# A change to a kernel

A Trainium2 kernel in raw Bass. Each change is traced through the code before it is run; then its result is given, and at the end why.

## The inputs

From the reference program:

~~~python
kernel_name = 'mk_flamingo_gated_d2_seqx_r8_4b876e'
~~~

The reference program's inputs, by name, type and shape:

~~~text
x: float32 [16, 128, 128]
ctx_1024: float32 [16, 77, 128]
g_xattn: float32 [2]
g_ffn: float32 [2]
L0_xattn_W: float32 [128, 128]
L0_xattn_b: float32 [128]
L0_ffn_input_ids: int32 [2, 64]
L0_ffn_gate_w: float32 [16, 128]
L0_ffn_gate_b: float32 [16]
L0_ffn_w13: float32 [16, 128, 128]
L0_ffn_w2: float32 [16, 128, 64]
L0_ffn_w13_s: float32 [128, 128]
L0_ffn_w2_s: float32 [128, 64]
L1_xattn_Wq: float32 [128, 128]
L1_xattn_bq: float32 [128]
L1_xattn_Wk: float32 [128, 128]
L1_xattn_bk: float32 [128]
L1_xattn_Wv: float32 [128, 128]
L1_xattn_bv: float32 [128]
L1_xattn_Wo: float32 [128, 128]
L1_xattn_bo: float32 [128]
L1_ffn_router_w: float32 [8, 128]
L1_ffn_up_proj: float32 [8, 128, 256]
L1_ffn_down_proj: float32 [8, 128, 128]
~~~

## The kernel

This version passes the check below. Parts that the changes do not touch are left out, as marked.

~~~python
from contextlib import ExitStack
import concourse.bass as bass
from concourse import mybir
F32 = mybir.dt.float32
F32R = mybir.dt.float32r
ALU = mybir.AluOpType
ACT = mybir.ActivationFunctionType
AX = mybir.AxisListType.X
P = 128
NB = 16
S = 77
GB = 4
NG = NB // GB
GT = GB * P
GS = GB * S
NH, HD = 16, 8
# ... lines 17 to 43 stand in the diff
    def __init__(self, name, phase, experts, topk, units, shared, scale, x_base, lo_base, route_base):
        self.name, self.phase, self.E, self.K = name, phase, experts, topk
        self.units, self.shared, self.scale = units, shared, scale
        self.H = units + shared
        self.W = experts + 8 - topk
        self.x_base, self.lo_base, self.route_base = x_base, lo_base, route_base
def flamingo(nc, x, ctx, g_xattn, g_ffn, w0, b0, gate_w, gate_b, w13, w2, w13_s, w2_s,
             wq, bq, wk, bk, wv, bv, wo, bo, router_w, up, down, ident, vs_seed, out):
    with ExitStack() as stack:
        at = [16512]
        def sb(name, shape, dt=F32, offset=None):
            size = 4
            for n in shape[1:]:
                size *= n
            if offset is None:
                offset = at[0]
                at[0] += -(-size // 32) * 32
            place[name] = offset
            return nc.alloc_sbuf_tensor_at(name, shape, dt, offset=offset)
        place = {}
        def psum(name, shape=(P, 512)):
            return stack.enter_context(nc.psum_tensor(name, list(shape), F32))
        def sem(name):
            return stack.enter_context(nc.semaphore(name))
        X = sb("X", [P, NB * P])
        xh = sb("xh", [P, 2 * GT], F32R)
        xl = sb("xl", [P, 2 * GT], F32R)
        xf = sb("xf", [P, GT], F32, place["xl"])
        w2raw = sb("w2raw", [P, NB * 64 + 128], F32, place["xh"])
        KS = sb("KS", [P, NB * HK], F32R)
        VS = sb("VS", [P, NB, NC * VW])
        WBH = sb("WBH", [P, 17 * P], F32R)
        WBL = sb("WBL", [P, 17 * P], F32R)
        UPH = sb("UPH", [P, 8 * 2 * P], F32R, place["WBH"])
        UPL = sb("UPL", [P, 8 * 2 * P], F32R, place["WBL"])
        W2T = sb("W2T", [P, 9, P])
        sg = sb("sg", [P, 2, GT])
        hb = sb("hb", [P, 2, GT])
        hs = sb("hs", [64, GT])
        w13raw = sb("w13raw", [P, 17 * P], F32, place["sg"])
# ... lines 84 to 89 stand in the diff
        downw = sb("downw", [P, 8, P], F32, place["cT"])
        MT = sb("MT", [P, NB * S + 48])
        pt = sb("pt", [P, NC * P], F32, place["MT"])
        Vn = sb("Vn", [P, NB, P])
        bctx = sb("bctx", [1, NB * S])
# ... lines 95 to 101 stand in the diff
        xn = sb("xn", [P, GT])
        wraw = sb("wraw", [P, 4, P], F32, place["xn"])
        WX = sb("WX", [P, 3, P])
        WQH = sb("WQH", [P, P], F32R)
        WQL = sb("WQL", [P, P], F32R)
        W0 = sb("W0", [P, P])
        graw = sb("graw", [24, P])
        GWH = sb("GWH", [P, 24], F32R)
        GWL = sb("GWL", [P, 24], F32R)
        kf = sb("kf", [P, GS], F32, place["sg"])
        kh = sb("kh", [P, GS], F32R, place["sg"] + 1 * 1280)
        kl = sb("kl", [P, GS], F32R, place["sg"] + 2 * 1280)
        PA = sb("PA", [P, GS], F32, place["sg"] + 3 * 1280)
# ... lines 115 to 122 stand in the diff
        mask4 = sb("mask4", [P, HG])
        ones = sb("ones", [1, P])
        cols = sb("cols", [P, 4])
        tg = sb("tg", [P, 4])
        mhalf = sb("mhalf", [P, GB])
        st = sb("st", [P, GB, 6])
        mv = sb("mv", [P, GB, 2])
        ve = sb("ve", [P, GB])
        rstd = sb("rstd", [P, GB])
# ... lines 132 to 138 stand in the diff
        valsB = sb("valsB", [P, GB, 20])
        valsD = sb("valsD", [P, GB, 14])
        repB = sb("repB", [P, GB, 20])
        repD = sb("repD", [P, GB, 14])
        top = sb("top", [P, GB, 8])
        keepB = sb("keepB", [P, GB, 8])
        keepD = sb("keepD", [P, GB, 8])
# ... lines 146 to 148 left out
        assert at[0] <= 229344, at[0]
        bank = [psum(f"bank{i}") for i in range(5)]
        Ybank = psum("Ybank", (P, 2 * 512))
        Tb = psum("Tb")
        Gb, Ub, Cb = bank[0:2], bank[2:4], bank[4]
        in_id, in_ctx, in_x, in_small, in_w = map(sem, ("in_id", "in_ctx", "in_x", "in_small", "in_w"))
        in_w13, in_w2, in_up, in_seed, in_vs = map(sem, ("in_w13", "in_w2", "in_up", "in_seed", "in_vs"))
        built = sem("built")
        d_set = sem("d_set")
        tg_rdy = sem("tg_rdy")
        su_mm, su_a, su_d = map(sem, ("su_mm", "su_a", "su_d"))
        stats, aggr, var_rdy, rstd_rdy, xn_rdy, xnT, xh_rdy, xl_rdy, x_done = map(sem, (
            "stats", "aggr", "var_rdy", "rstd_rdy", "xn_rdy", "xnT", "xh_rdy", "xl_rdy", "x_done"))
        a_sc, a_max, a_sub, a_exp, a_ptr, a_ptc, a_sum, a_rec, a_r, a_pv = map(sem, (
            "a_sc", "a_max", "a_sub", "a_exp", "a_ptr", "a_ptc", "a_sum", "a_rec", "a_r", "a_pv"))
        v_mm, v_done, k_mm, k_f, k_h, k_l, rk_mm, kr_done, ks_done = map(sem, (
            "v_mm", "v_done", "k_mm", "k_f", "k_h", "k_l", "rk_mm", "kr_done", "ks_done"))
        route = {n: sem("route_" + n) for n in (
            "mm", "act", "lgT", "exp", "mx", "sub", "score", "vals", "top", "keep", "rep", "msk", "w", "sum", "rec",
# ... lines 168 to 176 stand in the diff
        mD = Moe("D", 3, 8, 2, 8, 0, 1.0, 8, 8, 4)
        for m in (mB, mD):
            m.g_done, m.u_done = sem(m.name + "_gate"), sem(m.name + "_up")
            m.c_done, m.dn = sem(m.name + "_spread"), sem(m.name + "_down")
            m.s_done, m.t2 = sem(m.name + "_silu"), sem(m.name + "_gated")
            m.h_done = sem(m.name + "_hidden")
            m.us_done, m.ss_done = sem(m.name + "_s_up"), sem(m.name + "_s_silu")
        mB.wh, mB.wl, mB.wd, mB.sel, mB.vals, mB.rep, mB.keep = WBH, WBL, W2T, selB, valsB, repB, keepB
        mD.wh, mD.wl, mD.wd, mD.sel, mD.vals, mD.rep, mD.keep = UPH, UPL, downw, selD, valsD, repD, keepD
        mB.gcol, mB.ucol = (lambda k: k * P), (lambda k: (8 + k) * P)
        mD.gcol, mD.ucol = (lambda k: 2 * k * P), (lambda k: (2 * k + 1) * P)
        mB.gw, mD.gw = 0, 16
        mB.crow, mD.crow = 96, 0
        mB.spread = lambda k: selB[96:P, 2 * k:2 * k + 2, :].rearrange("p e i -> p (e i)")
        mD.spread = lambda k: selD[:, k:k + 1].to_broadcast([16, P])
        mB.tg, mD.tg = 2, 3
        passed = {e: sem(f"passed_{n}") for e, n in (
            (nc.vector, "dve"), (nc.tensor, "pe"), (nc.gpsimd, "pool"))}
        def wait_apart(eng, semaphore, value):
            eng.wait_ge(semaphore, value)
            eng.sem_inc(passed[eng], 1)
        def slot(g):
            return (g % 2) * GT
        pieces = value_pieces()
        block = stack.enter_context(nc.Block())
        @block.sync
        def _(sp):
            sp.dma_start(I[:], ident).then_inc(in_id, 16)
            sp.dma_start(CN[0:S, :, :], ctx.rearrange("b s d -> s b d")).then_inc(in_ctx, 16)
            for g in range(NG):
                sp.dma_start(X[:, g * GT:(g + 1) * GT].rearrange("p (b d) -> p b d", b=GB),
                             x[g * GB:(g + 1) * GB].rearrange("b t d -> t b d")).then_inc(in_x, 16)
            sp.dma_start(w2raw[:, 0:NB * 64].rearrange("p (e i) -> p e i", e=16),
# ... lines 210 to 221 stand in the diff
            sp.wait_ge(rk_mm, START + NG * NHG)
# ... lines 223 to 228 stand in the diff
                             X[:, g * GT:(g + 1) * GT].rearrange("p (b d) -> p b d", b=GB)).then_inc(stored, 16)
            sp.wait_ge(stored, 16 * NG)
        @block.gpsimd
        def _(pool):
            nc.gpsimd.memset(mhalf[:], -0.5)
            nc.gpsimd.memset(valsB[:], LOW)
            nc.gpsimd.memset(valsD[:], LOW)
            nc.gpsimd.memset(keepB[:], LOW)
            nc.gpsimd.memset(keepD[:], LOW)
# ... lines 238 to 243 stand in the diff
            def spread_keys(g):
                for s in range(NHG):
                    keys = kr[:, s, bass.ds(g * GS, GS)].rearrange("p (b k) -> p b k", b=GB)
                    dst = KS[:, bass.ds(g * (GB * HK), GB * HK)].rearrange(
                        "p (b s h k) -> p b s h k", b=GB, s=NHG, h=HG)[:, :, s]
                    for h in range(HG):
                        nc.gpsimd.tensor_tensor(dst[:, :, h], keys,
                                                mask4[:, h:h + 1].unsqueeze(2).to_broadcast([P, GB, S]),
                                                ALU.mult).then_inc(ks_done, 1)
            pool.wait_ge(built, 1)
            with pool.Fori(0, NG + 1) as g:
                inv_std(g + 1)
            pool.wait_ge(d_set, 1)
            pool.wait_ge(kr_done, START + NG * NHG)
# ... lines 258 to 269 stand in the diff
                wait_apart(pool, xn_rdy, 2 * NG + g + 1)
# ... lines 271 to 286 stand in the diff
            for g in range(NG):
                for b in range(GB):
                    i = tr(bank[g][:, b * S:(b + 1) * S], CN[0:S, g * GB + b, :], I[0:S, 0:S])
                i.then_inc(su_mm, 1)
            pe.wait_ge(in_w, 16 * 6)
            for n in range(4):
                i = tr(bank[4][:, n * P:(n + 1) * P], wraw[:, n, :], I[:])
            i.then_inc(su_mm, 1)
            i = tr(Tb[:, 0:24], graw[:], I[0:24, 0:24])
            i.then_inc(su_mm, 1)
            pe.wait_ge(in_small, 16 * 10)
            for g in range(NG):
                pe.wait_ge(su_a, g + 1)
                mm(bank[g][:, 0:GS], W0[:], cT[:, g * GS:(g + 1) * GS], start=True, stop=True).then_inc(su_mm, 1)
            for g in range(NG):
# ... lines 302 to 305 left out
                mm(Tb[0:1, 0:GS], cols[:, 0:1], cT[:, g * GS:(g + 1) * GS], start=True, stop=True).then_inc(su_mm, 1)
            pe.wait_ge(in_w13, 16 * 6)
            for n in range(5):
                bk = bank[n % 4] if n < 4 else bank[4]
                pe.wait_ge(su_a, 7 + n if n < 4 else 10)
                for j in range(4 * n, min(17, 4 * n + 4)):
                    i = tr(bk[:, j % 4 * P:j % 4 * P + P], w13raw[:, j * P:(j + 1) * P], I[:])
                i.then_inc(su_mm, 1)
            pe.wait_ge(in_w2, 16 * 3)
            for n in range(3):
                pe.wait_ge(su_a, 11 + n)
                pe.wait_ge(su_d, 7 + n)
                for j in range(4 * n, min(9, 4 * n + 4)):
                    i = tr(bank[n][:, j % 4 * P:j % 4 * P + P], w2raw[:, j * P:(j + 1) * P], I[:])
                i.then_inc(su_mm, 1)
            for g in range(NG):
                pe.wait_ge(su_a, 16 + min(g, 2))
                pe.wait_ge(su_d, 11)
                for t in range(GB):
                    b = g * GB + t
                    i = mm(bank[g][0:S, t * P:(t + 1) * P], cT[:, b * S:(b + 1) * S], WX[:, 1, :], start=True, stop=True)
                i.then_inc(v_mm, 1)
            pe.wait_ge(v_done, NG)
            def norm_T(n):
                pe.wait_ge(xn_rdy, n)
                for t in range(GB):
                    i = tr(Tb[:, t * P:(t + 1) * P], xn[:, t * P:(t + 1) * P], I[:])
                i.then_inc(xnT, 1)
            bS, bT, bO = bank[0], bank[1], Ybank[:, 0:GT]
            def a_scores(g):
                pe.wait_ge(xh_rdy, g + 1)
                pe.wait_ge(a_sub, START + g)
# ... lines 338 to 344 left out
            def a_keys(g):
                pe.wait_ge(kr_done, START + NHG * g)
                mm(bV[1][:, 0:GS], WX[:, 0, :], cT[:, bass.ds(g * GS, GS)], start=True, stop=True).then_inc(k_mm, 1)
            def a_repeat(g):
                pe.wait_ge(k_l, g + 1)
                for s in range(NHG):
                    mm(bV[s][:, 0:GS], RK[:, s, 2:6, :].rearrange("p a b -> p (a b)"), kh[:], start=True, stop=False)
                    mm(bV[s][:, 0:GS], RK[:, s, 0:4, :].rearrange("p a b -> p (a b)"), kl[:],
                       start=False, stop=True).then_inc(rk_mm, 1)
            def a_probs_T(g):
# ... lines 355 to 358 left out
                i.then_inc(a_ptr, 1)
            def a_mix(g):
                pe.wait_ge(a_ptc, START + g + 1)
                pe.wait_ge(x_done, START + g)
# ... lines 363 to 365 left out
                i.then_inc(a_pv, 1)
# ... lines 367 to 389 left out
            def m_spread(m, g, k):
                pe.wait_ge(m.h_done, START + m.H * g + k)
                if k == 0:
                    pe.wait_ge(route["rdy"], m.route_base + g + 1)
                mm(Cb[:], m.spread(k), ct[m.crow:m.crow + 2 * m.E, :], start=True, stop=True).then_inc(m.c_done, 1)
            def m_down(m, g, k):
                wait_apart(pe, m.h_done, START + m.H * g + k + 1)
                if k == 0:
                    pe.wait_ge(x_done, START + m.x_base + g - 1)
# ... lines 399 to 403 left out
                i.then_inc(m.dn, 1)
            def m_logits(m, g):
# ... lines 406 to 408 left out
                i.then_inc(route["mm"], 1)
# ... lines 410 to 414 left out
            def m_route_T(m, g):
# ... lines 416 to 418 left out
                i.then_inc(route["tr"], 1)
            def m_body(m, g, nxt):
                more = nxt is not None and nxt[1] is m
                m_spread(m, g, 0)
                for k in range(m.units):
# ... lines 424 to 429 left out
                    elif m.shared:
                        pe.wait_ge(m.h_done, START + m.H * g + m.units)
# ... lines 432 to 439 left out
                    if nxt is not None and nxt[1] is not None and k == m.units - 2:
                        m_route_T(nxt[1], nxt[2])
                if m.shared:
                    m_down(m, g, m.units)
            m = mB
            pe.wait_ge(kr_done, START + NG * NHG)
# ... lines 446 to 450 left out
            with pe.Fori(0, NG - 1) as g:
                m_body(m, g, (NG + g + 2, m, g + 1))
            m_body(m, NG - 1, (2 * NG + 1, None, 0))
            bS3 = [bank[0], bank[1], bank[2], bank[0]]
            bR = bank[3]
            bP = [bank[4], Ybank[:, 0:GT], bank[4]]
            bOut = Ybank[:, GT:2 * GT]
            def c_query(g):
                pe.wait_ge(xl_rdy, NG + g + 1)
                for n, (wp, xp) in enumerate(((WQH, xh), (WQH, xl), (WQL, xh))):
                    i = mm(Tb[:], wp[:], xp[:, bass.ds(slot(g), GT)], start=n == 0, stop=n == 2)
                i.then_inc(q_mm, 1)
            def c_repeat(g, s):
                if s == 0:
                    pe.wait_ge(q_l, g + 1)
                pe.wait_ge(qs_done, NHG * g + s)
                mm(Tb[:], RQ[:, s, 1:5, :].rearrange("p a b -> p (a b)"), qh[:], start=True, stop=False)
                mm(Tb[:], RQ[:, s, 0:4, :].rearrange("p a b -> p (a b)"), ql[:],
                   start=False, stop=True).then_inc(qs_mm, 1)
            def c_scores(g, t, s):
                n = GB * g + t
                if s == 0:
                    if t == 0:
                        pe.wait_ge(qs_done, NHG * g + NHG)
                    pe.wait_ge(c_sub, NHG * n)
                if s == 3:
                    pe.wait_ge(c_sub, NHG * n + 1)
                q = QS[:, s * GT + t * P:s * GT + (t + 1) * P]
                mm(bS3[s][:, 0:HG * S], q, KS[:, bass.ds(n * HK + s * HG * S, HG * S)],
                   start=True, stop=True).then_inc(c_sc, 1)
            need = [2, 4, 4]
            def c_transpose(g, t, r):
                n = GB * g + t
                pe.wait_ge(c_exp, NHG * n + need[r])
# ... lines 485 to 550 stand in the diff
            pe.wait_ge(in_up, 32)
            pe.wait_ge(c_fin, START + NB)
            m_up(m, 0, 0, ring=False)
            m_up(m, 0, 1, ring=False)
            with pe.Fori(0, NG - 1) as g:
                m_body(m, g, (3 * NG + g + 2, m, g + 1))
            m_body(m, NG - 1, None)
        @block.scalar
        def _(act):
            A = nc.scalar.activation
            for s in (kr_done, a_ptc, c_ev):
# ... lines 562 to 567 left out
            act.dma_start(cols[:, 0:1], b0.unsqueeze(1)).then_inc(in_small, 16)
            act.dma_start(cols[:, 1:2], bq.unsqueeze(1)).then_inc(in_small, 16)
            act.dma_start(cols[:, 2:3], bk.unsqueeze(1)).then_inc(in_small, 16)
            act.dma_start(cols[:, 3:4], bq.unsqueeze(1)).then_inc(in_small, 16)
            act.dma_start(tg[:, 0:2], g_xattn.partition_broadcast(P)).then_inc(in_small, 16)
            act.dma_start(tg[:, 2:4], g_ffn.partition_broadcast(P)).then_inc(in_small, 16)
# ... lines 574 to 577 left out
            for e in range(2):
                for u in range(2):
                    src = w13[e::2, 64 * u:64 * u + 64, :].rearrange("j i d -> i j d")
                    act.dma_start(raw[64 * e:64 * e + 64, u], src).then_inc(in_w13, 16)
# ... lines 582 to 584 left out
            A(tg[:], tg[:], ACT.Tanh).then_inc(tg_rdy, 1)
            A(cols[:, 1:2], cols[:, 1:2], ACT.Copy, scale=QSCALE).then_inc(tg_rdy, 1)
            for g in range(NG):
                act.wait_ge(su_mm, g + 1)
                A(cT[:, g * GS:(g + 1) * GS], bank[g][:, 0:GS], ACT.Copy).then_inc(su_a, 1)
            act.wait_ge(su_mm, 5)
            A(WQH[:], bank[4][:, 0:P], ACT.Copy).then_inc(su_a, 1)
            A(WX[:].rearrange("p a d -> p (a d)"), bank[4][:, P:4 * P], ACT.Copy).then_inc(su_a, 1)
            for g in range(NG):
                act.wait_ge(su_mm, 7 + g)
                A(MT[:, g * GS:(g + 1) * GS], bank[g][:, 0:GS], ACT.Copy).then_inc(su_a, 1)
            for n in range(5):
                act.wait_ge(su_mm, 15 + n)
                w = (min(17, 4 * n + 4) - 4 * n) * P
                A(WBH[:, 4 * n * P:4 * n * P + w], bank[n][:, 0:w], ACT.Copy).then_inc(su_a, 1)
            for n in range(3):
                act.wait_ge(su_mm, 20 + n)
                w = min(9, 4 * n + 4) - 4 * n
                A(W2T[:, 4 * n:4 * n + w, :].rearrange("p a d -> p (a d)"), bank[n][:, 0:w * P],
                  ACT.Copy).then_inc(su_a, 1)
            def norm_hi(n, dst):
                act.wait_ge(xnT, n)
                A(dst, Tb[:], ACT.Copy).then_inc(xh_rdy, 1)
            norm_hi(1, xf[:])
            def a_body(g, last):
                act.wait_ge(a_sub, START + g + 1)
                A(PA[:], PA[:], ACT.Exp).then_inc(a_exp, 1)
                act.wait_ge(k_mm, g + 1)
                A(kf[:], bank[3][:, 0:GS], ACT.Identity, bias=cols[:, 2:3]).then_inc(k_f, 1)
                act.wait_ge(k_f, g + 1)
                act.wait_ge(rk_mm, START + NHG * g)
                A(kh[:], kf[:], ACT.Copy).then_inc(k_h, 1)
                act.wait_ge(a_ptr, START + g + 1)
                act.wait_ge(a_pv, START + g)
                A(ptA[:], bank[1][0:S, :], ACT.Copy).then_inc(a_ptc, 1)
                norm_hi(g + 2, xh[:, 0:GT] if last else xf[:])
                for s in range(NHG):
                    act.wait_ge(rk_mm, START + NHG * g + s + 1)
                    src = [bank[2], bank[3], bank[4], Ybank[:, GT:2 * GT]][s]
                    A(kr[:, s, bass.ds(g * GS, GS)], src[:, 0:GS], ACT.Copy).then_inc(kr_done, 1)
# ... lines 625 to 627 left out
            def m_silu(m, g, k):
                act.wait_ge(m.g_done, m.units * g + k + 1)
                act.wait_ge(m.h_done, START + m.H * g + max(0, k - 1))
                A(sg[:, k % 2, :], Gb[k % 2][:], ACT.Silu).then_inc(m.s_done, 1)
            def m_route_act(m, g):
                act.wait_ge(route["mm"], m.route_base + g + 1)
                if m is mB:
                    A(lgT[0:m.E, :], Tb[0:m.E, :], ACT.Tanh, scale=0.5).then_inc(route["act"], 1)
                else:
                    A(lgT[0:m.E, :], Tb[0:m.E, :], ACT.Copy).then_inc(route["act"], 1)
            def m_route_exp(m, g):
                if m is mD:
                    act.wait_ge(route["sub"], g + 1)
                    A(score[:, :, 0:8], lgt[:, :, 0:8], ACT.Exp).then_inc(route["exp"], 1)
            def m_route_copy(m, g):
                act.wait_ge(route["tr"], m.route_base + g + 1)
                A(ct[m.crow:m.crow + 2 * m.E, :], Tb[0:2 * m.E, :], ACT.Copy).then_inc(route["rdy"], 1)
            def m_body(m, g, nxt):
                for k in range(m.units):
                    m_silu(m, g, k)
                    if nxt is not None and k == 2:
                        norm_hi(nxt[0], xh[:, bass.ds(slot(nxt[2]), GT)])
                    if nxt is not None and nxt[1] is not None and k == 4:
                        m_route_act(nxt[1], nxt[2])
                    if nxt is not None and nxt[1] is not None and k == 5:
                        m_route_exp(nxt[1], nxt[2])
                if m.shared:
                    act.wait_ge(m.us_done, g + 1)
                    act.wait_ge(m.dn, START + m.H * g)
                    A(hs[:], Cb[64:P, :], ACT.Silu).then_inc(m.ss_done, 1)
                if nxt is not None and nxt[1] is not None:
                    m_route_copy(nxt[1], nxt[2])
            m = mB
            m_route_act(m, 0)
            m_route_copy(m, 0)
            with act.Fori(0, NG - 1) as g:
                m_body(m, g, (NG + g + 2, m, g + 1))
            m_body(m, NG - 1, (2 * NG + 1, None, 0))
            def c_query(g):
                act.wait_ge(q_mm, g + 1)
                act.wait_ge(q_l, g)
                A(qf[:], Tb[:], ACT.Identity, bias=cols[:, 1:2], scale=QSCALE).then_inc(q_f, 1)
            def c_repeat(g, s):
                act.wait_ge(qs_mm, NHG * g + s + 1)
                A(QS[:, s * GT:(s + 1) * GT], Tb[:], ACT.Copy).then_inc(qs_done, 1)
            def c_exps(g, t, s):
                n = GB * g + t
                act.wait_ge(c_sub, NHG * n + s + 1)
                p = PX[:, t % 2, s * HG * S:(s + 1) * HG * S]
                A(p, p, ACT.Exp).then_inc(c_exp, 1)
            bPa = [bank[4], Ybank[:, 0:GT], bank[4]]
            def c_copy(g, t, r):
                n = GB * g + t
                act.wait_ge(c_tr, START + 3 * n + r + 1)
# ... lines 682 to 722 stand in the diff
                m_body(m, g, (3 * NG + g + 2, m, g + 1))
            m_body(m, NG - 1, None)
# ... lines 725 to 731 stand in the diff
            dve.wait_ge(in_small, 16 * 10)
            heads = I[:].rearrange("p (s r) -> p s r", s=NHG)
            for n in (2, 3):
                V.tensor_copy(RK[:, :, n, :], heads)
            for n in (3,):
                V.tensor_copy(RQ[:, :, n, :], heads)
            V.tensor_reduce(mask4[:], I[:].rearrange("p (t h d) -> p h t d", t=4, h=HG), mybir.AxisListType.XY, ALU.add)
            V.tensor_tensor(selB[96:P], I[96:P, 96:112].unsqueeze(2).to_broadcast([32, 16, 64]),
                            I[96:P, 112:P].unsqueeze(2).to_broadcast([32, 16, 64]), ALU.add)
            V.tensor_tensor(selD[:], I[0:16, 0:8], I[0:16, 8:16], ALU.add)
            V.tensor_copy(RQ[:, :, 1, :], heads).then_inc(d_set, 1)
            dve.wait_ge(tg_rdy, 1)
            V.tensor_scalar(tgbo[:], tgbo[:], tg[:, 1:2], None, ALU.mult).then_inc(d_set, 1)
            dve.wait_ge(su_a, 6)
            V.tensor_tensor(WQL[:], bank[4][:, 0:P], WQH[:].bitcast(F32), ALU.subtract).then_inc(su_d, 1)
# ... lines 747 to 753 left out
            for n in range(5):
# ... lines 755 to 757 left out
                V.tensor_tensor(WBL[:, c:c + w], bank[n][:, 0:w], WBH[:, c:c + w].bitcast(F32),
                                ALU.subtract).then_inc(su_d, 1)
            for g in range(NG):
                dve.wait_ge(v_mm, g + 1)
                V.tensor_tensor(Vn[0:S, g * GB:(g + 1) * GB, :], bank[g][0:S, :].rearrange("p (b d) -> p b d", b=GB),
                                bvr[0:S, :].unsqueeze(1).to_broadcast([S, GB, P]), ALU.add).then_inc(v_done, 1)
            def xt(g, t):
                return X[:, bass.ds(g * GT + t * P, P)]
            def norm_stats(n, g):
                for t in range(GB):
                    i = V.bn_stats(st[:, t, :], xt(g, t))
# ... lines 769 to 775 left out
            def norm_apply(n, g, first=False):
# ... lines 777 to 791 left out
            def a_body(g, nxt, last):
# ... lines 793 to 797 left out
                dve.wait_ge(a_ptr, START + g)
                V.tensor_tensor(pa, sc, amax[:].unsqueeze(2).to_broadcast([P, GB, S]), ALU.subtract).then_inc(a_sub, 1)
                if last:
                    dve.wait_ge(x_done, START + 1)
# ... lines 802 to 806 left out
                V.reciprocal(asum[:, 1, :], asum[:, 0, :]).then_inc(a_rec, 1)
# ... lines 808 to 810 left out
                V.tensor_scalar(asum[:, 2, :], asum[:, 1, :], tg[:, 0:1], None, ALU.mult).then_inc(a_r, 1)
                dve.wait_ge(a_r, g + 1)
                dve.wait_ge(a_pv, START + g + 1)
# ... lines 814 to 816 left out
                i.then_inc(x_done, 1)
# ... lines 818 to 821 left out
            def route_vals(m, g):
                n = m.route_base + g + 1
                if m is mB:
                    dve.wait_ge(route["lgT"], n)
                    V.tensor_scalar(score[:], Tb[:, 0:GB * 16].rearrange("p (t e) -> p t e", t=GB), 0.5, 0.5, ALU.mult, ALU.add).then_inc(route["score"], 1)
# ... lines 827 to 832 left out
            def route_sub(g):
                dve.wait_ge(route["lgT"], mD.route_base + g + 1)
# ... lines 835 to 851 left out
            def route_weights(m, g):
# ... lines 853 to 857 left out
                V.tensor_tensor(comb[:, :, 0:E], comb[:, :, 0:E], score[:, :, 0:E], ALU.mult).then_inc(route["w"], 1)
# ... lines 859 to 861 left out
                V.reciprocal(rsm[:, 1, :], rsm[:, 0, :]).then_inc(route["rec"], 1)
                dve.wait_ge(route["rec"], n)
                V.scalar_tensor_tensor(out=comb[:, :, 0:E], in0=comb[:, :, 0:E], scalar=m.scale,
                                       in1=rsm[:, 1, :].unsqueeze(2).to_broadcast([P, GB, E]),
                                       op0=ALU.mult, op1=ALU.mult).then_inc(route["comb"], 1)
# ... lines 867 to 871 left out
            def m_hidden(m, g, k):
                dve.wait_ge(m.s_done, m.units * g + k + 1)
                dve.wait_ge(m.u_done, m.units * g + k + 1)
                V.tensor_tensor(sg[:, k % 2, :], sg[:, k % 2, :], Ub[k % 2][:], ALU.mult).then_inc(m.t2, 1)
                dve.wait_ge(m.t2, m.units * g + k + 1)
                dve.wait_ge(m.c_done, m.units * g + k + 1)
                dve.wait_ge(m.dn, START + m.H * g + max(0, k - 1))
                V.tensor_tensor(hb[:, k % 2, :], sg[:, k % 2, :], Cb[:], ALU.mult).then_inc(m.h_done, 1)
            def m_body(m, g, nxt):
                for k in range(m.units):
                    m_hidden(m, g, k)
                    if nxt is None:
                        continue
                    n, nm, ng = nxt
# ... lines 886 to 891 left out
                    if nm is mD and k == 4:
                        route_sub(ng)
                    if nm is not None and k == 5:
# ... lines 895 to 897 left out
                if m.shared:
                    dve.wait_ge(m.ss_done, g + 1)
                    V.tensor_tensor(hs[:], hs[:], Cb[0:64, :], ALU.mult).then_inc(m.h_done, 1)
                dve.wait_ge(m.dn, START + m.H * g + m.H)
                for t in range(GB):
                    i = V.scalar_tensor_tensor(out=xt(g, t), in0=Ybank[:, bass.ds(slot(g) + t * P, P)],
                                               scalar=tg[:, m.tg:m.tg + 1], in1=xt(g, t), op0=ALU.mult, op1=ALU.add)
                i.then_inc(x_done, 1)
            m = mB
# ... lines 907 to 909 left out
            with dve.Fori(0, NG - 1) as g:
                m_body(m, g, (NG + g + 2, m, g + 1))
            m_body(m, NG - 1, (2 * NG + 1, None, 0))
            def c_split(g):
                dve.wait_ge(q_f, g + 1)
                dve.wait_ge(qs_mm, NHG * g)
                V.tensor_copy(qh[:], qf[:]).then_inc(q_h, 1)
                dve.wait_ge(q_h, g + 1)
                V.tensor_tensor(ql[:], qf[:], qh[:].bitcast(F32), ALU.subtract).then_inc(q_l, 1)
            bSd = [bank[0], bank[1], bank[2], bank[0]]
            def c_center(g, t, s, first=False):
                n = GB * g + t
                sc = bSd[s][:, 0:HG * S].rearrange("p (h k) -> p h k", h=HG)
                dve.wait_ge(c_sc, NHG * n + s + 1)
                V.reduce_max(cmx[:, s, :], sc, AX).then_inc(c_mx, 1)
                dve.wait_ge(c_mx, NHG * n + s + 1)
                if not first:
# ... lines 927 to 982 stand in the diff
            m_body(m, NG - 1, None)
_INS = ['x', 'ctx_1024', 'g_xattn', 'g_ffn', 'L0_xattn_W', 'L0_xattn_b', 'L0_ffn_gate_w', 'L0_ffn_gate_b',
        'L0_ffn_w13', 'L0_ffn_w2', 'L0_ffn_w13_s', 'L0_ffn_w2_s', 'L1_xattn_Wq', 'L1_xattn_bq', 'L1_xattn_Wk',
        'L1_xattn_bk', 'L1_xattn_Wv', 'L1_xattn_bv', 'L1_xattn_Wo', 'L1_xattn_bo', 'L1_ffn_router_w',
        'L1_ffn_up_proj', 'L1_ffn_down_proj']
def kernel(**inputs):
    import numpy as _np
# ... lines 990 to 998 stand in the diff
    for name in _INS + list(consts):
        a = _np.ascontiguousarray(consts[name] if name in consts else inputs[name])
        arrays[f"in_{name}"] = a
        args.append(nc.dram_tensor(f"in_{name}", a.shape, _mybir.dt.from_np(a.dtype), kind="ExternalInput").ap())
    args.append(nc.dram_tensor("out_x", (NB, P, P), _mybir.dt.float32, kind="ExternalOutput").ap())
    flamingo(nc, *args)
    r = _run(nc, [arrays], core_ids=[0])
    return r.results[0]["out_x"]
~~~

## The check

Each version is built for the chip and then run in the instruction-level simulator with its race detector on. The run must end, and the outputs must be finite and agree with the reference within bounds. A version can fail by a data race, a semaphore race, a deadlock, NaN or inf, wrong values, a read of memory that it has not written, or a refusal by the build. The simulator fills memory that was never written with NaN and refuses most reads of bytes that still belong to an earlier tile.

## Change 1, to the kernel above

~~~diff
--- before.py
+++ after.py
@@ -17,27 +17,32 @@
 HG = 4
 NHG = NH // HG
 HK = NH * S
-NC = -(-HK // P)
-HV = HD + 1
-VW = 3 * HV
+NU = 2
+UH = NH // NU
+UK = UH * S
+UD = UH * HD
+CU = -(-UK // P)
+NC = NU * CU
+VW = 3 * HD
 EPS = 1e-5
 START = 1
 LOW = -1e30
 GONE = -3e30
 QSCALE = float(HD) ** -0.5
 def chunk_rows(c):
-    return min(P, HK - c * P)
-def chunk_heads(c):
-    first = c * P // S
-    return first, (c * P + chunk_rows(c) - 1) // S - first + 1
+    return min(P, UK - c % CU * P)
+def chunk_col(c):
+    return c // CU * UK + c % CU * P
+def chunk_head(c):
+    return c % CU * P // S
 def value_pieces():
     out = []
     for h in range(NH):
         k = 0
         while k < S:
-            row = h * S + k
-            n = min(S - k, P - row % P)
-            out.append((h, row // P, row % P, k, n))
+            at = h % UH * S + k
+            n = min(S - k, P - at % P)
+            out.append((h, h // UH * CU + at // P, at % P, k, n))
             k += n
     return out
 class Moe:
@@ -84,6 +89,7 @@
         PX = sb("PX", [P, 2, HK], F32, place["sg"])
         kr = sb("kr", [P, NHG, NB * S])
         QS = sb("QS", [P, NHG * GT], F32R, place["kr"])
+        VX = sb("VX", [P, 2 * NC * P + 320], F32, place["kr"] + 4 * NHG * GT)
         CN = sb("CN", [P, NB, P])
         upraw = sb("upraw", [P, 8 * 2 * P], F32, place["CN"])
         cT = sb("cT", [P, NB * S])
@@ -95,7 +101,7 @@
         ct = sb("ct", [P, GT], F32R, place["bctx"])
         selB = sb("selB", [P, 16, 64], F32R, place["Vn"])
         selD = sb("selD", [16, 8], F32R)
-        ql = sb("ql", [P, GT], F32R, place["QS"] + 4 * NHG * GT)
+        ql = sb("ql", [P, GT], F32R, place["hs"])
         RK = sb("RK", [P, NHG, 6, 32], F32R)
         RQ = sb("RQ", [P, NHG, 5, 32], F32R, None)
         I = sb("I", [P, P])
@@ -115,8 +121,9 @@
         ptA = sb("ptA", [S, GT], F32, place["sg"] + 4 * 1280)
         qf = sb("qf", [P, GT], F32, place["W2T"])
         qh = sb("qh", [P, GT], F32R, place["W2T"] + 4 * GT)
-        On = sb("On", [P, P], F32, place["Vn"])
-        OTs = sb("OTs", [P, P], F32, place["Vn"] + 4 * P)
+        sumT = sb("sumT", [P, P], F32, place["Vn"])
+        recT = sb("recT", [P, P], F32, place["Vn"] + 4 * P)
+        OTs = sb("OTs", [P, P], F32, place["Vn"] + 8 * P)
         bvr = sb("bvr", [P, P])
         tgbo = sb("tgbo", [P, P])
         gbr = sb("gbr", [P, 16])
@@ -132,7 +139,6 @@
         amax = sb("amax", [P, GB])
         asum = sb("asum", [P, 3, GB])
         cmx = sb("cmx", [P, NHG, HG])
-        crs = sb("crs", [P, NH])
         lgT = sb("lgT", [16, GT], F32, place["bctx"] + 4 * GT)
         lgt = sb("lgt", [P, GB, 16])
         score = sb("score", [P, GB, 16])
@@ -168,9 +174,9 @@
             "comb", "hi", "lo", "tr", "rdy")}
         q_mm, q_f, q_h, q_l, qs_mm, qs_done, bo_add = map(sem, (
             "q_mm", "q_f", "q_h", "q_l", "qs_mm", "qs_done", "bo_add"))
-        c_sc, c_mx, c_sub, c_exp, c_tr, c_ev, c_pv, c_rs, c_norm, c_ot, c_otc, c_wo, c_fin = map(sem, (
-            "c_sc", "c_mx", "c_sub", "c_exp", "c_tr", "c_ev", "c_pv", "c_rs", "c_norm", "c_ot",
-            "c_otc", "c_wo", "c_fin"))
+        c_sc, c_mx, c_sub, c_exp, c_tr, c_ev, c_pv, c_sum, c_rs, c_norm, c_wo, c_fin = map(sem, (
+            "c_sc", "c_mx", "c_sub", "c_exp", "c_tr", "c_ev", "c_pv", "c_sum", "c_rs", "c_norm", "c_wo", "c_fin"))
+        vs_zero, vx_rdy = sem("vs_zero"), sem("vx_rdy")
         up_split = sem("up_split")
         stored = sem("stored")
         mB = Moe("B", 1, 16, 4, 8, 1, 2.5, 4, 0, 0)
@@ -210,12 +216,10 @@
                          w2.rearrange("e d i -> d e i")).then_inc(in_w2, 16)
             for n in range(2):
                 sp.dma_start(w2raw[:, NB * 64 + 64 * n:NB * 64 + 64 * n + 64], w2_s).then_inc(in_w2, 16)
-            for b in range(NB):
-                sp.dma_start(VS[:, b, :], vs_seed).then_inc(in_seed, 16)
-            sp.wait_ge(in_seed, 16 * NB)
+            sp.wait_ge(vs_zero, 1)
             sp.wait_ge(v_done, NG)
             for h, c, row, key, n in pieces:
-                col = c * VW + (h - chunk_heads(c)[0]) * HV
+                col = c * VW + (h % UH - chunk_head(c)) * HD
                 sp.dma_start(VS[row:row + n, :, col:col + HD],
                              Vn[key:key + n, :, h * HD:(h + 1) * HD]).then_inc(in_vs, 16)
             sp.wait_ge(a_pv, START + NG)
@@ -223,6 +227,9 @@
             sp.dma_start(upraw[:].rearrange("p (e n) -> p e n", e=8),
                          up.rearrange("e k n -> k e n")).then_inc(in_up, 16)
             sp.dma_start(downw[:], down.rearrange("e k n -> k e n")).then_inc(in_up, 16)
+            sp.wait_ge(ks_done, NG * NHG * HG)
+            for n in range(2):
+                sp.dma_start(VX[:, n * NC * P:(n + 1) * NC * P], vs_seed).then_inc(in_seed, 16)
             for g in range(NG):
                 sp.wait_ge(x_done, START + mD.x_base + g + 1)
                 sp.dma_start(out[g * GB:(g + 1) * GB].rearrange("b t d -> t b d"),
@@ -238,6 +245,7 @@
             nc.gpsimd.memset(RK[:].bitcast(F32), 0.0)
             nc.gpsimd.memset(RQ[:].bitcast(F32), 0.0)
             nc.gpsimd.memset(ones[:], 1.0).then_inc(built, 1)
+            nc.gpsimd.memset(VS[:], 0.0).then_inc(vs_zero, 1)
             def inv_std(n):
                 pool.wait_ge(var_rdy, n)
                 nc.gpsimd.tensor_tensor(rstd[:], ve[:], mhalf[:], ALU.pow).then_inc(rstd_rdy, 1)
@@ -258,12 +266,10 @@
             with pool.Fori(0, NG) as g:
                 inv_std(NG + g + 2)
                 spread_keys(g)
-            pool.wait_ge(mB.dn, START + NG * mB.H)
-            pool.wait_ge(in_up, 32)
-            for n in range(4):
-                part = slice(n * 512, (n + 1) * 512)
+            def split_up(n):
+                part = bass.ds(n * 512, 512)
                 nc.gpsimd.tensor_copy(UPH[:, part], upraw[:, part]).then_inc(up_split, 1)
-                pool.wait_ge(up_split, 2 * n + 1)
+                wait_apart(pool, up_split, 2 * n + 1)
                 nc.gpsimd.tensor_tensor(UPL[:, part], upraw[:, part], UPH[:, part].bitcast(F32),
                                         ALU.subtract).then_inc(up_split, 1)
             def add_bo(g):
@@ -271,16 +277,44 @@
                 xg = X[:, bass.ds(g * GT, GT)].rearrange("p (b d) -> p b d", b=GB)
                 nc.gpsimd.tensor_tensor(xg, xg, tgbo[:].unsqueeze(1).to_broadcast([P, GB, P]),
                                         ALU.add).then_inc(bo_add, 1)
+            def place_values(n, par, first=False):
+                if not first:
+                    wait_apart(pool, c_pv, START + n - 1)
+                src = VS[:, bass.ds(n, 1), :].rearrange("p a (u j d) -> p (a u) j d", u=NU, j=CU)
+                step = 2 * P + 3 * HD
+                half = CU * P + UD
+                for j in (0, 1):
+                    at = par * NC * P + j * P + chunk_head(j) * HD
+                    dst = VX[:, at:at + NU * half].rearrange("p (u r) -> p u r", u=NU)[:, :, 0:2 * step]
+                    dst = dst.rearrange("p u (i r) -> p u i r", i=2)[:, :, :, 0:VW]
+                    nc.gpsimd.tensor_copy(dst, src[:, :, j:j + 3:2, :])
+                for u in range(NU):
+                    at = par * NC * P + u * half + 4 * P + chunk_head(4) * HD
+                    i = nc.gpsimd.tensor_copy(VX[:, at:at + 2 * HD], src[:, u, 4, 0:2 * HD])
+                i.then_inc(vx_rdy, 1)
+            def c_body(g, nxt, last):
+                add_bo(g)
+                for t in range(GB):
+                    if t == 0:
+                        inv_std(nxt)
+                    if not (last and t == GB - 1):
+                        place_values(GB * g + t + 1, (t + 1) % 2)
+                    if t == 1:
+                        split_up(g)
+            pool.wait_ge(in_seed, 32)
+            pool.wait_ge(in_vs, 16 * len(pieces))
+            place_values(0, 0, first=True)
+            pool.wait_ge(mB.dn, START + NG * mB.H)
+            pool.wait_ge(in_up, 32)
             with pool.Fori(0, NG - 1) as g:
-                add_bo(g)
-                inv_std(2 * NG + g + 2)
-            add_bo(NG - 1)
-            with pool.Fori(0, NG) as g:
-                inv_std(3 * NG + g + 1)
+                c_body(g, 2 * NG + g + 2, False)
+            c_body(NG - 1, 3 * NG + 1, True)
+            with pool.Fori(0, NG - 1) as g:
+                inv_std(3 * NG + g + 2)
         @block.tensor
         def _(pe):
             mm, tr = nc.tensor.matmul, nc.tensor.transpose
-            for s in (rk_mm, a_ptr, a_pv, mB.dn, mD.dn, c_tr, c_pv, c_ot, c_wo):
+            for s in (rk_mm, a_ptr, a_pv, mB.dn, mD.dn, c_tr, c_pv, c_wo):
                 pe.sem_inc(s, START)
             pe.wait_ge(in_id, 16)
             pe.wait_ge(in_ctx, 16)
@@ -485,66 +519,59 @@
                 pe.wait_ge(c_ev, START + 3 * n + (1 if r == 2 else 0))
                 for c in range(4 * r, min(NC, 4 * r + 4)):
                     w = chunk_rows(c)
-                    i = tr(bP[r][0:w, c % 4 * P:c % 4 * P + P], PX[:, t % 2, c * P:c * P + w], I[:])
+                    i = tr(bP[r][0:w, c % 4 * P:c % 4 * P + P], PX[:, t % 2, chunk_col(c):chunk_col(c) + w], I[:])
                 i.then_inc(c_tr, 1)
             def c_mix(g, t):
                 n = GB * g + t
                 pe.wait_ge(c_ev, START + 3 * n + 3)
+                pe.wait_ge(vx_rdy, n + 1)
                 pe.wait_ge(c_norm, START + n)
                 for c in range(NC):
                     w = chunk_rows(c)
-                    h, nh = chunk_heads(c)
-                    v = VS[0:w, bass.ds(n, 1), c * VW:c * VW + nh * HV].rearrange("p a d -> p (a d)")
-                    i = mm(bOut[:, h * HV:(h + nh) * HV], pt[0:w, c * P:(c + 1) * P], v,
-                           start=c == 0, stop=c == NC - 1, skip_group_check=True)
+                    v = (t % 2 * NC + c) * P
+                    i = mm(bOut[:, c // CU * P:(c // CU + 1) * P], VX[0:w, v:v + P], pt[0:w, c * P:(c + 1) * P],
+                           start=c % CU == 0, stop=c % CU == CU - 1)
                 i.then_inc(c_pv, 1)
-            def c_out_T(g, t):
+            def c_project(g, t):
                 n = GB * g + t
                 pe.wait_ge(c_norm, START + n + 1)
                 pe.wait_ge(c_fin, START + n)
-                tr(bR[:, 0:P], On[:], I[:]).then_inc(c_ot, 1)
-            def c_project(g, t):
-                pe.wait_ge(c_otc, GB * g + t + 1)
-                mm(bR[:, 2 * P:3 * P], OTs[:], WX[:, 2, :], start=True, stop=True).then_inc(c_wo, 1)
-            def c_body(g, nxt):
+                mm(bR[:, 0:P], OTs[:], WX[:, 2, :], start=True, stop=True).then_inc(c_wo, 1)
+            def c_body(g, first, last):
                 for t in range(GB):
                     n1 = (g, t + 1) if t + 1 < GB else (g + 1, 0)
-                    ahead = t + 1 < GB or nxt is not None
                     for s in range(NHG):
                         if s < 3:
                             c_transpose(g, t, s)
-                        if s == 3 and t:
-                            c_out_T(g, t - 1)
-                        if ahead:
+                        if s == 3 and (t or not first):
+                            c_project(*((g, t - 1) if t else (g - 1, GB - 1)))
+                        if t + 1 < GB or not last:
                             c_scores(*n1, s)
-                        if t == 2 and nxt is not None:
+                        if t == 2 and not last:
                             c_repeat(g + 1, s)
-                    if t:
-                        c_project(g, t - 1)
                     c_mix(g, t)
                     if t == 0:
                         norm_T(2 * NG + 2 + g)
                     if t == 1:
-                        if nxt is not None:
+                        if not last:
                             c_query(g + 1)
                         else:
                             m_logits(mD, 0)
-                    if t == 2 and nxt is None:
+                    if t == 2 and last:
                         m_logits_T(mD, 0)
-                c_out_T(g, GB - 1)
-                c_project(g, GB - 1)
             c_query(0)
             for s in range(NHG):
                 c_repeat(0, s)
             pe.wait_ge(ks_done, NG * NHG * HG)
-            pe.wait_ge(in_vs, 16 * len(pieces))
             pe.wait_ge(x_done, START + 2 * NG)
             pe.wait_ge(mB.h_done, START + NG * mB.H)
             for s in range(NHG):
                 c_scores(0, 0, s)
-            with pe.Fori(0, NG - 1) as g:
-                c_body(g, g + 1)
-            c_body(NG - 1, None)
+            c_body(0, True, False)
+            with pe.Fori(1, NG - 1) as g:
+                c_body(g, False, False)
+            c_body(NG - 1, False, True)
+            c_project(NG - 1, GB - 1)
             m_route_T(mD, 0)
             m = mD
             pe.wait_ge(up_split, 8)
@@ -682,41 +709,43 @@
                 act.wait_ge(c_pv, START + n)
                 w = min(NC, 4 * r + 4) * P - 4 * r * P
                 A(pt[:, 4 * r * P:4 * r * P + w], bPa[r][:, 0:w], ACT.Copy).then_inc(c_ev, 1)
-            def c_out_copy(g, t):
-                act.wait_ge(c_ot, START + GB * g + t + 1)
-                act.wait_ge(c_wo, START + GB * g + t)
-                A(OTs[:], bank[3][:, 0:P], ACT.Copy).then_inc(c_otc, 1)
-            def c_body(g, more):
+            def c_sums(g, t):
+                n = GB * g + t
+                act.wait_ge(c_pv, START + n + 1)
+                act.wait_ge(c_rs, START + n)
+                A(sumT[0:UD, :], Ybank[UD:P, GT:GT + P], ACT.Copy)
+                A(sumT[UD:P, :], Ybank[0:UD, GT + P:GT + 2 * P], ACT.Copy).then_inc(c_sum, 1)
+            def c_body(g, first, last):
                 for t in range(GB):
                     n1 = (g, t + 1) if t + 1 < GB else (g + 1, 0)
-                    ahead = t + 1 < GB or more
+                    if t or not first:
+                        c_sums(*((g, t - 1) if t else (g - 1, GB - 1)))
                     for s in range(NHG):
                         if s < 3:
                             c_copy(g, t, s)
-                        if s == 3 and t:
-                            c_out_copy(g, t - 1)
-                        if t == 2 and more:
+                        if t == 2 and not last:
                             c_repeat(g + 1, s)
-                        if ahead:
+                        if t + 1 < GB or not last:
                             c_exps(*n1, s)
                     if t == 0:
                         norm_hi(2 * NG + 2 + g, xh[:, bass.ds(slot(g + 1), GT)])
-                    if t == 1 and more:
+                    if t == 1 and not last:
                         c_query(g + 1)
-                    if t == 1 and not more:
+                    if t == 1 and last:
                         m_route_act(mD, 0)
-                    if t == 2 and not more:
+                    if t == 2 and last:
                         m_route_exp(mD, 0)
-                c_out_copy(g, GB - 1)
             c_query(0)
             act.wait_ge(ks_done, NG * NHG * HG)
             for s in range(NHG):
                 c_repeat(0, s)
             for s in range(NHG):
                 c_exps(0, 0, s)
-            with act.Fori(0, NG - 1) as g:
-                c_body(g, True)
-            c_body(NG - 1, False)
+            c_body(0, True, False)
+            with act.Fori(1, NG - 1) as g:
+                c_body(g, False, False)
+            c_body(NG - 1, False, True)
+            c_sums(NG - 1, GB - 1)
             m_route_copy(mD, 0)
             m = mD
             with act.Fori(0, NG - 1) as g:
@@ -725,7 +754,7 @@
         @block.vector
         def _(dve):
             V = nc.vector
-            for s in (a_sub, x_done, mB.h_done, mD.h_done, c_norm, c_fin):
+            for s in (a_sub, x_done, mB.h_done, mD.h_done, c_norm, c_fin, c_rs):
                 dve.sem_inc(s, START)
             dve.wait_ge(in_id, 16)
             dve.wait_ge(built, 1)
@@ -927,56 +956,61 @@
                     dve.wait_ge(c_tr, START + 3 * n - 3)
                 V.tensor_tensor(PX[:, t % 2, s * HG * S:(s + 1) * HG * S].rearrange("p (h k) -> p h k", h=HG), sc,
                                 cmx[:, s, :].unsqueeze(2).to_broadcast([P, HG, S]), ALU.subtract).then_inc(c_sub, 1)
+            def c_reciprocal(g, t):
+                n = GB * g + t
+                dve.wait_ge(c_sum, n + 1)
+                V.reciprocal(recT[:], sumT[:]).then_inc(c_rs, 1)
             def c_normalize(g, t):
                 n = GB * g + t
-                o = Ybank[:, GT:GT + NH * HV].rearrange("p (h d) -> p h d", h=NH)
-                dve.wait_ge(c_pv, START + n + 1)
-                V.reciprocal(crs[:].unsqueeze(2), o[:, :, HD:HV]).then_inc(c_rs, 1)
-                dve.wait_ge(c_rs, n + 1)
-                dve.wait_ge(c_ot, START + n)
-                V.tensor_tensor(On[:].rearrange("p (h d) -> p h d", h=NH), o[:, :, 0:HD],
-                                crs[:].unsqueeze(2).to_broadcast([P, NH, HD]), ALU.mult).then_inc(c_norm, 1)
+                dve.wait_ge(c_rs, START + n + 1)
+                dve.wait_ge(c_wo, START + n)
+                V.tensor_tensor(OTs[0:UD, :], Ybank[0:UD, GT:GT + P], recT[0:UD, :], ALU.mult)
+                V.tensor_tensor(OTs[UD:P, :], Ybank[UD:P, GT + P:GT + 2 * P], recT[UD:P, :],
+                                ALU.mult).then_inc(c_norm, 1)
             def c_final(g, t):
                 n = GB * g + t
                 if t == 0:
                     dve.wait_ge(bo_add, g + 1)
                 dve.wait_ge(c_wo, START + n + 1)
-                V.scalar_tensor_tensor(out=xt(g, t), in0=bank[3][:, 2 * P:3 * P], scalar=tg[:, 1:2], in1=xt(g, t),
+                V.scalar_tensor_tensor(out=xt(g, t), in0=bank[3][:, 0:P], scalar=tg[:, 1:2], in1=xt(g, t),
                                        op0=ALU.mult, op1=ALU.add).then_inc(c_fin, 1)
-            def c_body(g, more):
-                nxt = g + 1 if more else 0
+            def c_body(g, first, last):
+                nxt = 0 if last else g + 1
                 for t in range(GB):
                     n1 = (g, t + 1) if t + 1 < GB else (g + 1, 0)
-                    ahead = t + 1 < GB or more
+                    before = (g, t - 1) if t else None if first else (g - 1, GB - 1)
                     if t == 1:
                         norm_lo(2 * NG + 2 + g, g + 1)
                     for s in range(NHG):
-                        if ahead:
+                        if t + 1 < GB or not last:
                             c_center(*n1, s)
-                        if s == 2 and t:
-                            c_final(g, t - 1)
+                        if s == 0 and before:
+                            c_reciprocal(*before)
+                        if s == 1 and before:
+                            c_normalize(*before)
+                        if s == 3 and before:
+                            c_final(*before)
                         if s == 1 and t == 0:
                             norm_stats(2 * NG + 2 + g, nxt)
                         if s == 3 and t == 0:
                             norm_apply(2 * NG + 2 + g, nxt)
-                        if s == 3 and t == 1 and more:
-                            pass
-                    c_normalize(g, t)
-                    if t == 1 and more:
+                    if t == 1 and not last:
                         c_split(g + 1)
-                    if t == 2 and not more:
+                    if t == 2 and last:
                         route_sub(0)
                         route_vals(mD, 0)
                         route_pick(mD, 0)
                         route_weights(mD, 0)
-                c_final(g, GB - 1)
-            dve.wait_ge(ks_done, NG * NHG * HG)
             c_split(0)
             for s in range(NHG):
                 c_center(0, 0, s, first=True)
-            with dve.Fori(0, NG - 1) as g:
-                c_body(g, True)
-            c_body(NG - 1, False)
+            c_body(0, True, False)
+            with dve.Fori(1, NG - 1) as g:
+                c_body(g, False, False)
+            c_body(NG - 1, False, True)
+            c_reciprocal(NG - 1, GB - 1)
+            c_normalize(NG - 1, GB - 1)
+            c_final(NG - 1, GB - 1)
             m = mD
             with dve.Fori(0, NG - 1) as g:
                 m_body(m, g, (3 * NG + g + 2, m, g + 1))
@@ -990,9 +1024,10 @@
     import concourse.bacc as _bacc
     from concourse import mybir as _mybir
     from concourse.bass_utils import run_bass_kernel_spmd as _run
-    seed = _np.zeros((P, NC * VW), _np.float32)
+    seed = _np.zeros((P, NC * P), _np.float32)
     for h, c, row, _, n in value_pieces():
-        seed[row:row + n, c * VW + (h - chunk_heads(c)[0]) * HV + HD] = 1.0
+        ones = c * P + (1 - h // UH) * UD + h % UH * HD
+        seed[row:row + n, ones:ones + HD] = 1.0
     consts = {'ident': _np.eye(P, dtype=_np.float32), 'vs_seed': seed}
     nc = _bacc.Bacc("TRN2", target_bir_lowering=False, num_devices=1)
     arrays, args = {}, []
~~~

### Trace

1. The diff, hunk by hunk.
 - Constants: `NU=2, UH=8, UK=616, UD=64, CU=5, NC=10, VW=24`, with helpers `chunk_rows`, `chunk_col`, `chunk_head`, `value_pieces`.
 - `VX` is new, placed at `kr + 4*NHG*GT`.
 - `ql` moves from the tail of `kr` to `place["hs"]`.
 - `On` gives way to `sumT`, `recT`, `OTs`, all in `Vn`. `crs` goes.
 - Semaphores `c_ot`, `c_otc` go; `c_sum`, `vs_zero`, `vx_rdy` arrive.
 - SP: the seed DMAs go to `VX` after `ks_done`, and the VS pieces wait on `vs_zero`.
 - Pool: a memset of `VS`, then `place_values`, `split_up` and `c_body`.
 - PE: `c_transpose` columns, a transposed `c_mix` into Ybank bank 1, and `c_project` in bank[3] columns 0:P.
 - ACT: `c_sums` replaces `c_out_copy`.
 - DVE: `c_rs` starts at START, `c_reciprocal` and `c_normalize` are reworked, and `wait_ge(ks_done)` is removed.
 - Host: the seed becomes [P, 1280].

2. Helper arithmetic. Each unit has 616 rows in chunks of 128, 128, 128, 128, 104. First heads are 0, 1, 3, 4, 6. Chunk 1 holds rows 128 to 255, heads 1 to 3, and chunk 3 holds heads 4 to 6. Three heads of 8 columns fit `VW=24`, and chunk 4 holds heads 6 and 7, which matches its `2 * HD` copy. This closes.

3. `VX` bytes: (2*10*128+320)*4 = 11520. `kr` is 4*16*77*4 = 19712 and `QS` takes 8192; 8192+11520 = 19712, so it fits exactly. The seed is issued after `sp.wait_ge(ks_done, NG * NHG * HG)`, which follows the last read of `kr` by `spread_keys`. Closed.

4. `place_values` strides. For j=0, chunks 0 and 2 start at 0 and 256+24=280; `step` is 2*128+24=280. For j=1 they are 136 and 416, difference 280. The unit shift is 640+64=704 = `half`, which puts unit 1's values in columns 64 to 127. The largest slice, at par=1, ends at 1280+136+1408=2824, below 2880. The ones stand at column 64 for unit 0 and 0 for unit 1, so the denominators land in Ybank rows 64:128 and 0:64, as `c_sums` reads them. GpSimd touches only SBUF here. Legal.

5. Is `VX` reused too early? `wait_apart(pool, c_pv, START + n - 1)` means mixes 0 to n-2 are done, and buffer n%2 was last read by mix n-2. PE waits `vx_rdy` at n+1. Closed. The first call waits `in_seed` 32 and all the pieces.

6. The mix/sum chain. PE writes Ybank bank 1 and increments `c_pv`. ACT waits `c_pv` START+n+1 and copies to `sumT`, then `c_sum`. DVE waits it, writes `recT`, increments `c_rs`, waits `c_rs` START+n+1, and multiplies into `OTs`. PE waits `c_norm` START+n+1 to project, and the next mix waits `c_norm` START+n+1 too. ACT and DVE never read the bank together, since `c_sum` stands between. The two-instruction halves rest on ACT and DVE being strict FIFO. `OTs` reuse waits `c_wo` START+n. Each DVE multiply has one PSUM and one SBUF tensor, so the VectorE limit of one PSUM tensor input holds. Closed.

7. Moved buffer `ql`. Neighbours: `sg` is [P,2,512], 4096 bytes; `hb` 4096; `hs` 2048, allocated in succession with no explicit offset. So `hs` begins at sg+8192, and `ql` covers sg+8192 to sg+10240. `PX = sb("PX", [P, 2, HK], F32, place["sg"])` covers 2*1232*4 = 9856 bytes from `sg`. The two overlap on sg+8192 to sg+9856: slot 1 of `PX` begins at 4928, so the shared part is its elements 816 to 1231, that is `ql` columns 0 to 415. Formerly `ql` lay behind `QS`, away from `PX`. Is the pair ever live together?

8. First use: `c_split(0)` writes `ql` and `c_repeat(0, s)` reads it four times before any `c_scores`. The first centers fill slot 0, bytes 0 to 4928. Slot 1 is written by `c_center(0,1,s)`, after `c_sc` from scores that PE issues after those repeats; PE matmuls complete in order. No clash for group 0.

9. Steady use, g=0. At t=1 PE issues transposes of slot 1, then `c_mix(0,1)`, then `c_query(1)`. DVE's `c_split(1)` waits `q_f` 2, which follows `q_mm` 2, so those transposes are done before `ql` is written. That end closes.

10. The reading end, t=2. PE runs, for each s: `c_transpose` (only for s < 3), then at s=3 `c_project`, then `c_scores(0,3,s)`, then `c_repeat(1,s)`, whose second matmul reads `ql[:]`. DVE at t=2 runs `c_center(0,3,s)`, which writes `PX[:, 1, s*308:(s+1)*308]`. For s=2 that is elements 616 to 923, and for s=3 924 to 1231; both hit `ql`.

11. What orders DVE's s=2 write after `c_repeat(1,2)` and `c_repeat(1,3)`? With n=3, its waits are `c_sc` at 4*3+3=15, met by `c_scores(0,3,2)`, which PE issues before `c_repeat(1,2)`; `c_mx`, its own; and `c_tr` at START+3*3-3=7, met by the transposes of n=1. Before it on the DVE queue stand `c_reciprocal` (`c_sum`) and `c_normalize` (`c_rs`, `c_wo`) for t=1; none names `qs_mm` or `qs_done`. No printed wait orders them.

12. The opposite order is not imposed either. `c_repeat(1,2)` waits only `qs_done` 4+2=6, from ACT's copy of repeat 1. `c_repeat(1,3)` comes after `c_scores(0,3,3)`, which waits `c_sub` 13, the s=0 center only; its `c_project` waits `c_norm` and `c_fin`. So the s=2 and s=3 writes are unordered with these reads. ACT's `c_exps` then rewrites the same bytes in place. Repeat 3 may read centred scores as `ql`, so values would be harmed as well.

13. The same happens in the middle Fori trips, g=1 and 2, where `t == 2 and not last` calls `c_repeat`. At the last group no repeat runs.

14. Remaining places. `ql` against `hs` from the MoE: PE's `c_query(0)` follows mB's last down matmul, so `q_f` covers it. Pool's `split_up(g)` makes eight increments over four groups, matching `up_split, 8`. `inv_std` runs for n = 2NG+2 to 3NG+1, then 3NG+2 to 4NG, in step with the norms. No deadlock shows.

15. Weighing: the `ql`/`PX` overlap at t=2 is an unordered write and read of the same SBUF bytes, present on every schedule since no semaphore joins them. Wrong values are a secondary effect of the same fault. The forecast is a report of a data race between DVE's `PX` write and PE's `ql` read.

Verdict before the run: it fails with a data race (chance of passing: 6 in 100).

### Result

The version failed with a data race.

~~~text
RaceCondition: Single-core race (core 0)
WRITE(PX_65) without proper synchronization with prior op READ(ql_80) which is PE instruction #721, but this WRITE is only synchronized with PE instructions through #719.
Prior Instruction I-1344 :  PE Matmult out=[dt.float32@Tb_set:[[512, 128], [1, 512]]] in=[dt.float32r@ql_80_set:[[512, 128], [1, 512]], dt.float32r@RQ_82_set+320:[[640, 128], [1, 128]]] start_tensor_calc=False stop_tensor_calc=True tile_size=(128, 128) tile_position=(0, 0)  update:S[qs_mm]++1
Current Instruction I-3793 : DVE TensorTensor wait:S[c_tr]>=7 out=[dt.float32@PX_65_set+1848:[[2464, 128], [1, 308]]] in=[dt.float32@bank2_set:[[512, 128], [1, 308]], dt.float32@cmx_117_set+8:[[16, 128], [1, 4], [0, 77]]] op=AluOpType.subtract  update:S[c_sub]++1
~~~

## Trying a fix

Step 11 found it. `PX_65_set+1848` is slot 1, s=2 (1232+616); `RQ_82_set+320` makes the `ql` read `c_repeat(1,2)`. `ql` needs bytes idle here: `Vn`+4096, past `selB` and `OTs`, once the `in_vs` DMAs finish reading `Vn`. A `qs_mm` wait would stall centers.

~~~diff
--- before.py
+++ after.py
@@ -102,5 +102,5 @@
         selB = sb("selB", [P, 16, 64], F32R, place["Vn"])
         selD = sb("selD", [16, 8], F32R)
-        ql = sb("ql", [P, GT], F32R, place["hs"])
+        ql = sb("ql", [P, GT], F32R, place["Vn"] + 8 * GT)
         RK = sb("RK", [P, NHG, 6, 32], F32R)
         RQ = sb("RQ", [P, NHG, 5, 32], F32R, None)
@@ -1002,4 +1002,5 @@
                         route_pick(mD, 0)
                         route_weights(mD, 0)
+            dve.wait_ge(in_vs, 16 * len(pieces))
             c_split(0)
             for s in range(NHG):
~~~

`ql` then covers `Vn`+4096 to 6144, apart from `PX`, `selB` and the three tiles ending at 1536. The full `in_vs` count orders its first write after the DMA reads; later writes keep the `qs_mm` wait. SP issues those DMAs without needing `c_split`, so no cycle arises, and no space is added. The risk is a second fault in the new value or denominator chain, which the race stopped short of testing. Chance of passing: 77 in 100.

The patched version passed the check.

The pass shows no further fault within the check, the denominator chain included; the patched version was not run on a chip. The patch cures the fault: `ql` and `PX` no longer share bytes. The move and the `in_vs` wait were not tested apart. DVE's first split now also waits for all the `VS` pieces. A `qs_mm` wait in `c_center` is another place to mend, not tried here.

## Why change 1 failed

The deciding rule comes from code and message; the Trainium skill's architecture page says engines synchronize only through semaphores. PE's issue order cannot hold back DVE once the counts DVE waits for are met. Before the change separate bytes protected the pair: `ql` lay behind `QS`, outside `PX`, so no wait was needed. A chip could let repeat 3 read centred scores as `ql` (not run).

The trace in hindsight. The forecast was right. Steps 7, 10 and 11 decided it: the byte overlap, PE issuing the score before the repeat, and the three waits of `c_center`. These three steps hold. Step 12 overstates one pair: the s=3 write waits `c_sc` 16, from `c_scores(0,3,3)`, which PE issues after `c_repeat(1,2)`, so that write is ordered after repeat 2's read and is unordered only with repeat 3's. The result settles the doubt of step 7, whether the pair is live together. It reports only the repeat 2 read for g=0. The repeat 3 damage in step 12 and the g=1 and 2 trips in step 13 follow from the code but were not reported. The trace named no second fault, and the patched version's pass showed none.

To carry over. When a buffer is moved onto another's address, add up which other overlays cover those bytes, here a double-buffered slot. Then, in each loop trip, check that the last use of either buffer is ordered before the other's next write; between engines that takes a semaphore wait, direct or through a chain of waits.
